# Causal attention between two mixture-of-experts layers

A Trainium2 kernel in Tile, and a series of changes to it. Each change is traced through the code, then its result is given.

Eight batches of 1024 rows pass through a mixture-of-experts layer, causal attention and a second mixture-of-experts layer, with normalisation, and with residuals in the `xs` tiles. A main loop of 24 periods runs dense expert matmuls on TensorE; each period has 18 slots, `U0` to `U8` and `D0` to `D8`, and `at` hangs attention, routing and sorting work on them. For the first four batches the second layer is done in two sorted chunks: rows are scattered by expert into a DRAM tile, `Rows` pushes them through one expert per 128-row tile into `results`, and each row then gathers its four outcomes and adds them to its residual. Under `tc.manual_schedule()` every engine's stream follows the code, and tracked dependencies and pool slots produce the waits between engines. Most loads and stores leave on `nc.sync`; scatters and gathers leave on `nc.gpsimd`.

## The inputs

The reference program's inputs, by name, type and shape:

~~~text
L0_attn_x: float32 [8, 1024, 128]
L0_attn_w_q: float32 [128, 128]
L0_attn_w_k: float32 [128, 128]
L0_attn_w_v: float32 [128, 128]
L0_ffn_input_ids: int32 [2, 64]
L0_ffn_gate_w: float32 [16, 128]
L0_ffn_gate_b: float32 [16]
L0_ffn_w13: float32 [16, 128, 128]
L0_ffn_w2: float32 [16, 128, 64]
L0_ffn_w13_s: float32 [128, 128]
L0_ffn_w2_s: float32 [128, 64]
~~~

## The kernel

This version passes the check below.

~~~python
import math
from contextlib import ExitStack
import concourse.bass as bass
import concourse.tile as tile
from concourse import mybir
from concourse.ap import dram_disjoint_views
from concourse.masks import make_causal_mask, make_identity, make_upper_triangular
from concourse._compat import with_exitstack
F32 = mybir.dt.float32
I32 = mybir.dt.int32
AF = mybir.ActivationFunctionType
ALU = mybir.AluOpType
AX = mybir.AxisListType
PSUM = bass.MemoryType.PSUM
P = 128
TOPK = 4
ROUTE_SCALE = 2.5
LN_EPS = 1e-5
TAKEN = 3.0e38
PAD = -3.0e38
MASKED = -1.0e30
@with_exitstack
def kernel_body(
    ctx: ExitStack,
    tc: tile.TileContext,
    x: bass.AP,
    w_qkv: bass.AP,
    gate_w: bass.AP,
    gate_b: bass.AP,
    w_gate: bass.AP,
    w_up: bass.AP,
    w_sh: bass.AP,
    w_down: bass.AP,
    w_sh_down: bass.AP,
    rope: bass.AP,
    w_table: bass.AP,
    out: bass.AP,
):
    nc = tc.nc
    B, S, D = x.shape
    E = gate_w.shape[1]
    I = w_sh_down.shape[0]
    NT = S // P
    GT = 4
    NG = NT // GT
    W = GT * P
    EI = E * I
    NP = EI // P
    SCALE = 1.0 / math.sqrt(D)
    assert D == P and 2 * I == P and NG == 2 and B == 8
    const = ctx.enter_context(tc.tile_pool(name="const", bufs=1))
    xpool = ctx.enter_context(tc.tile_pool(name="xpool", bufs=5))
    sort = ctx.enter_context(tc.tile_pool(name="sort", bufs=2))
    store = ctx.enter_context(tc.tile_pool(name="store", bufs=1, space=bass.MemoryType.DRAM))
    ln = ctx.enter_context(tc.tile_pool(name="ln", bufs=2))
    small = ctx.enter_context(tc.tile_pool(name="small", bufs=2))
    work = ctx.enter_context(tc.tile_pool(name="work", bufs=3))
    big = ctx.enter_context(tc.tile_pool(name="big", bufs=2))
    att = ctx.enter_context(tc.tile_pool(name="att", bufs=2))
    dram = ctx.enter_context(tc.tile_pool(name="dram", bufs=3, space=bass.MemoryType.DRAM))
    ps_all = ctx.enter_context(tc.tile_pool(name="ps_all", bufs=1, space=PSUM))
    psum = ps_all.tile([P, 8 * W], F32, name="psum")
    def bank(i, n=1):
        return psum[:, i * W : (i + n) * W]
    held = {n: set() for n in range(8)}
    by_age = [6, 7, 1, 2, 3, 4, 5]
    now = [-1]
    def other_bank():
        for n in by_age:
            free = not held[n] & {now[0] - 1, now[0], now[0] + 1} and now[0] >= 0
            if n > 5 or free:
                by_age.remove(n)
                by_age.append(n)
                return bank(n)
    def tiles_of(ap):
        return ap.rearrange("p (j q) -> p j q", q=P)
    ident = const.tile([P, P], F32, name="ident")
    make_identity(nc, ident)
    causal = const.tile([P, P], F32, name="causal")
    make_causal_mask(nc, causal, MASKED)
    neg_half = const.tile([P, GT], F32, name="neg_half")
    nc.gpsimd.memset(neg_half, -0.5)
    biased = []
    for n in range(4):
        bi = const.tile([P, GT, E + TOPK], F32, name=f"biased{n}")
        nc.gpsimd.memset(bi[:, :, E:], PAD)
        biased.append(bi)
    tri = const.tile([P, P], F32, name="tri")
    make_upper_triangular(nc, tri, 1.0, diag=False)
    ones = const.tile([P, P], F32, name="ones")
    nc.gpsimd.memset(ones, 1.0)
    CB = 2
    CT = CB * NT
    NS = CT * TOPK + E
    counts_i = const.tile([P, CT], I32, name="counts_i")
    nc.gpsimd.iota(counts_i, pattern=[[P, CT]], base=0, channel_multiplier=0)
    number_i = const.tile([P, 1], I32, name="number_i")
    nc.gpsimd.iota(number_i, pattern=[[0, 1]], base=0, channel_multiplier=1)
    counts = const.tile([P, CT], F32, name="counts")
    nc.gpsimd.tensor_copy(counts, counts_i)
    number = const.tile([P, 1], F32, name="number")
    nc.gpsimd.tensor_copy(number, number_i)
    LEAD = 8
    sums = []
    for n in range(2):
        sm = const.tile([P, LEAD + CT, E], F32, name=f"sums{n}")
        nc.gpsimd.memset(sm[:, :LEAD, :], 0.0)
        es = const.tile([P, LEAD + E], F32, name=f"esums{n}")
        nc.gpsimd.memset(es[:, :LEAD], 0.0)
        sums.append((sm, es))
    zeros = sums[0][0][:, :LEAD, :].rearrange("p t e -> p (t e)")
    ctx.enter_context(tc.manual_schedule())
    xs, mvs = [None] * B, {}
    def load_x(b, g):
        if g == 0:
            xs[b] = xpool.tile([P, NT, D], F32, tag="x", name=f"x{b}")
        tiles = slice(g * GT, (g + 1) * GT)
        nc.sync.dma_start(
            out=xs[b][:, tiles, :], in_=x[b].rearrange("(t p) d -> p t d", p=P)[:, tiles, :]
        )
    load_x(0, 0)
    SW = P // GT
    gw = const.tile([P, SW], F32, name="gw")
    nc.vector.memset(gw[:, E:], 0.0)
    nc.scalar.dma_start(out=gw[:, :E], in_=gate_w)
    gb = const.tile([P, E], F32, name="gb")
    nc.scalar.dma_start(out=gb, in_=gate_b.broadcast_to([P, E]))
    ws = const.tile([P, 2 * I], F32, name="ws")
    nc.scalar.dma_start(out=ws, in_=w_sh)
    wg = const.tile([P, EI], F32, name="wg")
    wu = const.tile([P, EI], F32, name="wu")
    for n in range(2):
        cols = slice(n * EI // 2, (n + 1) * EI // 2)
        nc.scalar.dma_start(out=wg[:, cols], in_=w_gate[:, cols])
        nc.scalar.dma_start(out=wu[:, cols], in_=w_up[:, cols])
    load_x(0, 1)
    load_x(1, 0)
    wd = const.tile([P, NP, D], F32, name="wd")
    nc.sync.dma_start(out=wd, in_=w_down.rearrange("(n p) d -> p n d", p=P))
    wsd = const.tile([P, 2, D], F32, name="wsd")
    for n in range(2):
        rows = slice(n * I, (n + 1) * I)
        nc.vector.memset(wsd[rows, 1 - n, :], 0.0)
        nc.sync.dma_start(out=wsd[rows, n, :], in_=w_sh_down)
    wqkv = const.tile([P, 3, D], F32, name="wqkv")
    cs = const.tile([P, 2, S], F32, name="cs")
    for n in range(19):
        nc.tensor.matmul(bank(2)[:, :P], ident, ident, start=True, stop=True)
    def stats(key, b, tiles):
        if key not in mvs:
            mvs[key] = small.tile([P, NT, 2], F32, tag="mv", name=f"mv_{key}", bufs=16)
        for t in tiles:
            st = small.tile([P, 6], F32, tag="st", name=f"st_{key}_{t}", bufs=3)
            nc.vector.bn_stats(st, xs[b][:, t, :])
            nc.vector.bn_aggr(mvs[key][:, t, :], st)
    def deviation(key, g):
        tiles = slice(g * GT, (g + 1) * GT)
        rstd = small.tile([P, GT], F32, tag="rstd", name=f"rs_{key}_{g}", bufs=6)
        nc.vector.tensor_scalar(rstd, mvs[key][:, tiles, 1], LN_EPS, None, ALU.add)
        nc.gpsimd.tensor_tensor(rstd, rstd, neg_half, ALU.pow)
        return rstd
    def normed(key, b, g, rstd, tag="xn", bufs=3):
        xn = ln.tile([P, GT, D], F32, tag=tag, name=f"xn_{key}_{g}", bufs=bufs)
        for j in range(GT):
            t = g * GT + j
            nc.vector.tensor_scalar(
                xn[:, j, :], xs[b][:, t, :], mvs[key][:, t, 0:1], rstd[:, j : j + 1],
                ALU.subtract, ALU.mult,
            )
        return xn
    def transposed(key, g, xn, hT):
        pt = other_bank()
        for j in range(GT):
            nc.tensor.transpose(tiles_of(pt)[:, j, :], xn[:, j, :], ident)
        nc.scalar.copy(hT, pt)
    class Group:
        chunk = None
        def __init__(self, layer, b, g, n):
            self.layer, self.b, self.g, self.n = layer, b, g, n
            self.nm = f"{layer}_{b}_{g}"
            self.key = f"f{layer}_{b}"
        def norm_a(self):
            self.rstd = deviation(self.key, self.g)
        def norm_b(self):
            self.xn = normed(self.key, self.b, self.g, self.rstd)
        def turn(self):
            self.hT = ln.tile([P, W], F32, tag="hT", name=f"hT_{self.nm}")
            transposed(self.key, self.g, self.xn, self.hT)
        def route_a(self):
            lt = other_bank()[:, :P]
            for j in range(GT):
                nc.tensor.matmul(
                    lt[j * SW : (j + 1) * SW, :], gw, self.hT[:, j * P : (j + 1) * P],
                    start=True, stop=True, tile_position=(0, j * SW),
                )
            self.lt = small.tile([P, P], F32, tag="lt", name=f"lt_{self.nm}", bufs=1)
            nc.scalar.copy(self.lt, lt)
        def route_b(self):
            self.lg = other_bank()[:, :P]
            nc.tensor.transpose(self.lg, self.lt, ident)
        def score(self):
            self.sc = small.tile([P, GT, E], F32, tag="sc", name=f"sc_{self.nm}")
            lg = self.lg.rearrange("p (j e) -> p j e", e=SW)[:, :, :E]
            nc.scalar.activation(self.sc, lg, AF.Exp, scale=-1.0)
        def top_a(self):
            nc.vector.tensor_scalar(self.sc, self.sc, 1.0, None, ALU.add)
            nc.vector.reciprocal(self.sc, self.sc)
            self.bi = biased[self.n % 2 + (2 if self.chunk else 0)]
            nc.vector.tensor_tensor(
                self.bi[:, :, :E], self.sc, gb.unsqueeze(1).broadcast_to([P, GT, E]), ALU.add
            )
            self.m8 = small.tile([P, GT, 8], F32, tag="m8", name=f"m8_{self.nm}")
            for j in range(GT):
                nc.vector.max(self.m8[:, j, :], self.bi[:, j, :E])
            nc.vector.memset(self.m8[:, :, TOPK:], PAD)
        def top_b(self):
            self.rp = small.tile([P, GT, E + TOPK], F32, tag="rp", name=f"rp_{self.nm}")
            for j in range(GT):
                nc.vector.match_replace(
                    self.rp[:, j, :], self.m8[:, j, :], self.bi[:, j, :], TAKEN
                )
        def top_c(self):
            sel = small.tile([P, GT, E], F32, tag="sel", name=f"sel_{self.nm}")
            nc.vector.tensor_tensor(sel, self.rp[:, :, :E], self.bi[:, :, :E], ALU.not_equal)
            nc.vector.tensor_tensor(sel, sel, self.sc, ALU.mult)
            tot = small.tile([P, GT], F32, tag="tot", name=f"tot_{self.nm}", bufs=3)
            nc.vector.tensor_reduce(tot, sel, AX.X, ALU.add)
            nc.vector.reciprocal(tot, tot)
            self.comb = small.tile([P, E, GT], F32, tag="comb", name=f"comb_{self.nm}")
            nc.vector.scalar_tensor_tensor(
                self.comb.rearrange("p e t -> p t e"), sel, ROUTE_SCALE,
                tot.unsqueeze(2).broadcast_to([P, GT, E]), ALU.mult, ALU.mult,
            )
        def spread(self):
            n = E * GT
            ct = other_bank()[:, :P]
            nc.tensor.transpose(ct[:n, :], self.comb.rearrange("p e t -> p (e t)"), ident)
            cT = small.tile([P, P], F32, tag="cT", name=f"cT_{self.nm}", bufs=1)
            nc.scalar.copy(cT[:n, :], ct[:n, :])
            cd = dram.tile([E, W], F32, tag="cd", name=f"cd_{self.nm}")
            nc.sync.dma_start(out=cd.rearrange("e (t p) -> (e t) p", p=P), in_=cT[:n, :])
            self.pairs = cd.rearrange("(n h) s -> h n s", h=2)
            self.cb = [None] * 2
        def load_weights(self, half, parts=1):
            N = NP // 2
            cb = big.tile([P, N, W], F32, tag="cb", name=f"cb_{self.nm}_{half}")
            self.cb[half] = cb
            for q in range(parts):
                ns = slice(q * N // parts, (q + 1) * N // parts)
                src = slice(half * N + ns.start, half * N + ns.stop)
                for h in range(2):
                    nc.sync.dma_start(
                        out=cb[h * I : (h + 1) * I, ns, :],
                        in_=self.pairs[h, src, :].unsqueeze(0).broadcast_to([I, N // parts, W]),
                    )
        def gate(self, k):
            units = slice(k * P, (k + 1) * P)
            nc.tensor.matmul(
                bank(2 * (k % 2) + 1), wg[:, units], self.hT, start=True, stop=True
            )
        def up(self, k):
            if k == 0:
                self.hidT = big.tile([P, NP, W], F32, tag="hidT", name=f"hidT_{self.nm}", bufs=1)
            nm = f"{self.nm}_{k}"
            units = slice(k * P, (k + 1) * P)
            g_ps, u_ps = bank(2 * (k % 2) + 1), bank(2 * (k % 2))
            if self.n > 0 or k > 0:
                self.gate(k)
            nc.tensor.matmul(u_ps, wu[:, units], self.hT, start=True, stop=True)
            sg = work.tile([P, W], F32, tag="sg", name=f"sg_{nm}")
            nc.scalar.activation(sg, g_ps, AF.Silu)
            hid = self.hidT[:, k, :]
            nc.vector.tensor_tensor(hid, u_ps, sg, ALU.mult)
        def weigh(self, k):
            hid = self.hidT[:, k, :]
            cb = self.cb[2 * k // NP][:, k % (NP // 2), :]
            engine = nc.vector if self.n >= NPER - 4 and k % 2 else nc.gpsimd
            engine.tensor_tensor(hid, hid, cb, ALU.mult)
        def y_of(self, j):
            return bank(0 if self.n < NPER - 1 or j < GT // 2 else 1)[:, j * P : (j + 1) * P]
        def down(self, k, tiles=range(GT)):
            for j in tiles:
                nc.tensor.matmul(
                    self.y_of(j), self.hidT[:, k, j * P : (j + 1) * P], wd[:, k, :],
                    start=(k == 0 and self.n == 0 and j == tiles[0]),
                    stop=(k == NP - 1 and j == tiles[-1]),
                )
        def down_shared(self, tiles=range(GT)):
            for j in tiles:
                nc.tensor.matmul(
                    self.y_of(j), self.sh[:, j * P : (j + 1) * P], wsd[:, self.n % 2, :],
                    start=(self.n > 0 and j == tiles[0]), stop=False,
                )
        def add(self, tiles=range(GT), queue=nc.sync):
            n = 0 if tiles[0] == 0 else 1
            y = tiles_of(bank(n))[:, tiles[0] : tiles[-1] + 1, :]
            ts = slice(self.g * GT + tiles[0], self.g * GT + tiles[-1] + 1)
            xg = xs[self.b][:, ts, :]
            nc.vector.scalar_tensor_tensor(xg, y, 0.5, xg, ALU.mult, ALU.add)
            if self.layer == 1:
                queue.dma_start(
                    out=out[self.b].rearrange("(t p) d -> p t d", p=P)[:, ts, :], in_=xg
                )
    class Shared:
        def __init__(self, pair):
            self.pair = pair
        def up(self):
            self.h = work.tile([P, W], F32, tag="sh", name=f"sh_{self.pair[0].nm}", bufs=1)
            for n, gr in enumerate(self.pair):
                s_ps = other_bank()
                nc.tensor.matmul(s_ps, ws, gr.hT, start=True, stop=True)
                ss = work.tile([P, W], F32, tag="sg", name=f"ss_{gr.nm}")
                nc.scalar.activation(ss[I:, :], s_ps[:I, :], AF.Silu)
                nc.vector.tensor_tensor(
                    self.h[n * I : (n + 1) * I, :], s_ps[I:, :], ss[I:, :], ALU.mult
                )
                gr.sh = self.h
    class SortedGroup(Group):
        def __init__(self, layer, b, g, n, chunk):
            super().__init__(layer, b, g, n)
            self.chunk = chunk
            self.tiles = slice(n * GT, (n + 1) * GT)
            self.got = {}
        def norm_b(self):
            self.xn = normed(self.key, self.b, self.g, self.rstd, "xnc", CB * NG + 2)
        def turn(self):
            self.hT = ln.tile([P, W], F32, tag="hTs", name=f"hT_{self.nm}", bufs=3)
            transposed(self.key, self.g, self.xn, self.hT)
        def top_c(self):
            chosen = self.chunk.chosen[:, self.tiles, :]
            nc.vector.tensor_tensor(chosen, self.rp[:, :, :E], self.bi[:, :, :E], ALU.not_equal)
            sel = small.tile([P, GT, E], F32, tag="sel", name=f"sel_{self.nm}")
            nc.vector.tensor_tensor(sel, chosen, self.sc, ALU.mult)
            tot = small.tile([P, GT], F32, tag="tot", name=f"tot_{self.nm}", bufs=3)
            nc.vector.tensor_reduce(tot, sel, AX.X, ALU.add)
            nc.vector.reciprocal(tot, tot)
            nc.vector.scalar_tensor_tensor(
                self.chunk.comb[:, self.tiles, :], sel, 0.5 * ROUTE_SCALE,
                tot.unsqueeze(2).broadcast_to([P, GT, E]), ALU.mult, ALU.mult,
            )
        def shared_up(self):
            p = other_bank()
            nc.tensor.matmul(p, ws, self.hT, start=True, stop=True)
            ss = work.tile([P, W], F32, tag="sg", name=f"ss_{self.nm}")
            nc.scalar.activation(ss[I:, :], p[:I, :], AF.Silu)
            self.h = work.tile([P, W], F32, tag="hs", name=f"sh_{self.nm}", bufs=2)
            nc.vector.tensor_tensor(self.h[:I, :], p[I:, :], ss[I:, :], ALU.mult)
        def shared(self):
            y = other_bank()
            for j in range(GT):
                cols = slice(j * P, (j + 1) * P)
                nc.tensor.matmul(
                    y[:, cols], self.h[:I, cols], wsd[:I, 0, :], start=True, stop=True
                )
            tiles = slice(self.g * GT, (self.g + 1) * GT)
            xg = xs[self.b][:, tiles, :]
            nc.vector.scalar_tensor_tensor(xg, tiles_of(y), 0.5, xg, ALU.mult, ALU.add)
            self.kept = dram.tile([P, GT, D], F32, tag="kept", name=f"kept_{self.nm}", bufs=8)
            nc.sync.dma_start(out=self.kept, in_=xg)
        def fetch(self):
            self.x = sort.tile([P, GT, D], F32, tag="xr", name=f"xr_{self.nm}", bufs=1)
            nc.sync.dma_start(out=self.x, in_=self.kept)
        def gather(self, j, k):
            if k == 0:
                self.got[j] = sort.tile([P, TOPK, D], F32, tag="got", name=f"got_{self.nm}_{j}")
            t = self.n * GT + j
            nc.gpsimd.indirect_dma_start(
                out=self.got[j][:, k, :], out_offset=None, in_=self.chunk.results,
                in_offset=bass.IndirectOffsetOnAxis(ap=self.chunk.place[:, t, k : k + 1], axis=0),
            )
        def gathered(self, j):
            t = self.n * GT + j
            xt = self.x[:, j, :]
            for k in range(TOPK):
                nc.vector.scalar_tensor_tensor(
                    xt, self.got[j][:, k, :], self.chunk.weight[:, t, k : k + 1], xt,
                    ALU.mult, ALU.add,
                )
            if j == GT - 1:
                tiles = slice(self.g * GT, (self.g + 1) * GT)
                nc.sync.dma_start(
                    out=out[self.b].rearrange("(t p) d -> p t d", p=P)[:, tiles, :], in_=self.x
                )
    class Chunk:
        def __init__(self, n, layer, batches):
            self.n = n
            self.groups = [
                SortedGroup(layer, b, g, NG * m + g, self)
                for m, b in enumerate(batches) for g in range(NG)
            ]
            self.rows = store.tile([NS * P, D], F32, name=f"rows{n}")
            self.views = dram_disjoint_views(self.rows, CT * TOPK)
            self.results = store.tile([NS * P, D], F32, name=f"results{n}")
        def clear(self, part, parts):
            n = NS * P // parts
            nc.sync.dma_start(
                out=self.rows[part * n : (part + 1) * n, :].rearrange("(p a) d -> p a d", p=P),
                in_=zeros.unsqueeze(1).broadcast_to([P, n // P, D]),
            )
        def begin(self):
            n = self.n
            self.chosen = sort.tile([P, CT, E], F32, tag="chosen", name=f"chosen{n}", bufs=1)
            self.comb = sort.tile([P, CT, E], F32, tag="combc", name=f"combc{n}", bufs=1)
        def sums_of(self, k, steps, first):
            for m, d in enumerate(steps):
                a, b = sums[m % 2][k], sums[(m + 1) % 2][k]
                n = a.shape[1] - LEAD
                nc.vector.tensor_tensor(
                    b[:, LEAD:], a[:, LEAD:], a[:, LEAD - d : LEAD - d + n], ALU.add
                )
            return sums[len(steps) % 2][k]
        def count(self):
            flat = self.chosen.rearrange("p t e -> p (t e)")
            pk = other_bank()
            n = CT * E
            nc.tensor.matmul(pk[:, :n], ones, flat, start=True, stop=True)
            nc.tensor.matmul(pk[:, n : 2 * n], tri, flat, start=True, stop=True)
            nc.vector.tensor_copy(
                sums[0][0][:, LEAD:, :], pk[:, :n].rearrange("p (t e) -> p t e", e=E)
            )
            at = self.at = sort.tile([P, CT, E], F32, tag="at", name=f"at{self.n}", bufs=1)
            run_ = self.sums_of(0, (1, 2, 4, 8), None)
            nc.vector.tensor_tensor(
                at, pk[:, n : 2 * n].rearrange("p (t e) -> p t e", e=E),
                run_[:, LEAD - 1 : LEAD - 1 + CT, :], ALU.add,
            )
            tot = run_[:, LEAD + CT - 1, :]
            above = work.tile([P, E, CT], F32, tag="sg", name=f"above{self.n}")
            nc.vector.tensor_tensor(
                above, tot.unsqueeze(2).broadcast_to([P, E, CT]),
                counts.unsqueeze(1).broadcast_to([P, E, CT]), ALU.is_gt,
            )
            nc.vector.tensor_reduce(sums[0][1][:, LEAD:], above, AX.X, ALU.add)
            ends = self.ends = self.sums_of(1, (1, 2, 4, 8), None)
            base = small.tile([P, E], F32, tag="base", name=f"base{self.n}", bufs=1)
            nc.vector.tensor_scalar(
                base, ends[:, LEAD - 1 : LEAD - 1 + E], float(P), 1.0, ALU.mult, ALU.add
            )
            upto = small.tile([P, E], F32, tag="upto", name=f"upto{self.n}", bufs=1)
            nc.vector.tensor_scalar(upto, ends[:, LEAD:], number, None, ALU.is_le)
            owner = small.tile([P, 1], F32, tag="owner", name=f"owner{self.n}", bufs=1)
            nc.vector.tensor_reduce(owner, upto, AX.X, ALU.add)
            self.owners = small.tile([P, SW], F32, tag="owners", name=f"ows{self.n}", bufs=1)
            nc.vector.tensor_scalar(
                self.owners, owner.broadcast_to([P, SW]), E - 1.0, None, ALU.min
            )
            nc.vector.tensor_tensor(
                at, at, base.unsqueeze(1).broadcast_to([P, CT, E]), ALU.add
            )
            nc.vector.tensor_tensor(at, at, self.chosen, ALU.mult)
        def places(self):
            self.top = sort.tile([P, CT, 8], F32, tag="top8", name=f"top8_{self.n}")
            for t in range(CT):
                nc.vector.max(self.top[:, t, :], self.at[:, t, :])
            self.place = sort.tile([P, CT, TOPK], I32, tag="place", name=f"place{self.n}")
            nc.vector.tensor_scalar(
                self.place, self.top[:, :, :TOPK], -1.0, None, ALU.add
            )
            op = other_bank()[:SW, :P]
            nc.tensor.matmul(op, self.owners, ident, start=True, stop=True)
            self.owner = sort.tile([1, P], I32, tag="owner", name=f"owner_i{self.n}")
            nc.vector.tensor_scalar(self.owner, op[:1, :], float(D), None, ALU.mult)
        def weights(self, m):
            if m == 0:
                self.weight = sort.tile([P, CT, TOPK], F32, tag="wk", name=f"wk{self.n}")
            tiles = slice(m * GT, (m + 1) * GT)
            eq = work.tile([P, GT, TOPK, E], F32, tag="sg", name=f"eq{self.n}_{m}")
            shape = [P, GT, TOPK, E]
            nc.vector.tensor_tensor(
                eq, self.at[:, tiles, :].unsqueeze(2).broadcast_to(shape),
                self.top[:, tiles, :TOPK].unsqueeze(3).broadcast_to(shape), ALU.is_equal,
            )
            nc.vector.tensor_tensor(
                eq, eq, self.comb[:, tiles, :].unsqueeze(2).broadcast_to(shape), ALU.mult
            )
            nc.vector.tensor_reduce(self.weight[:, tiles, :], eq, AX.X, ALU.add)
        def scatter(self, t, k):
            nc.gpsimd.indirect_dma_start(
                out=self.views[t * TOPK + k],
                out_offset=bass.IndirectOffsetOnAxis(ap=self.place[:, t, k : k + 1], axis=0),
                in_=self.groups[t // GT].xn[:, t % GT, :], in_offset=None,
            )
    class Rows:
        def __init__(self, chunk, i):
            self.chunk, self.i, self.nm = chunk, i, f"{chunk.n}_{i}"
        def load(self):
            self.x = []
            for h in range(2):
                q = 2 * self.i + h
                x = sort.tile([P, GT, D], F32, tag="xs", name=f"xs{self.nm}_{h}")
                nc.sync.dma_start(
                    out=x,
                    in_=self.chunk.rows[q * W : (q + 1) * W, :].rearrange("(t p) d -> p t d", p=P),
                )
                self.x.append(x)
        def load_experts(self):
            self.w = []
            for h in range(2):
                q = 2 * self.i + h
                w = sort.tile([P, GT, 2 * D], F32, tag="wt", name=f"wt{self.nm}_{h}", bufs=4)
                _, rows = nc.values_load_multi_w_load_instructions(
                    self.chunk.owner[0:1, q * GT : (q + 1) * GT], engines=[mybir.EngineType.SP],
                    min_val=0, max_val=(E - 1) * D,
                    skip_runtime_bounds_check_because="the owner is held below the number of experts",
                )
                for j, row in enumerate(rows):
                    nc.sync.dma_start(out=w[:, j, :], in_=w_table[bass.ds(row, D), :])
                self.w.append(w)
        def turn(self):
            self.hT = []
            for h in range(2):
                hT = ln.tile([P, W], F32, tag="hTs", name=f"hTs{self.nm}_{h}", bufs=3)
                pt = other_bank()
                for j in range(GT):
                    nc.tensor.transpose(tiles_of(pt)[:, j, :], self.x[h][:, j, :], ident)
                (nc.scalar.copy, nc.vector.tensor_copy)[h](hT, pt)
                self.hT.append(hT)
        def up(self):
            self.h = work.tile([P, W], F32, tag="hs", name=f"hs{self.nm}", bufs=2)
            for h in range(2):
                p = other_bank()
                for j in range(GT):
                    cols = slice(j * P, (j + 1) * P)
                    nc.tensor.matmul(
                        p[:, cols], self.w[h][:, j, :D], self.hT[h][:, cols], start=True, stop=True
                    )
                ss = work.tile([P, W], F32, tag="sg", name=f"sq{self.nm}_{h}")
                nc.scalar.activation(ss[I:, :], p[:I, :], AF.Silu)
                nc.vector.tensor_tensor(
                    self.h[h * I : (h + 1) * I, :], p[I:, :], ss[I:, :], ALU.mult
                )
        def down(self):
            ps = [other_bank(), other_bank()]
            for j in range(GT):
                for h in range(2):
                    rows, cols = slice(h * I, (h + 1) * I), slice(j * P, (j + 1) * P)
                    nc.tensor.matmul(
                        ps[h][:, cols], self.h[rows, cols], self.w[h][rows, j, D:],
                        start=True, stop=True, tile_position=(h * I, 0),
                    )
            for h in range(2):
                q = 2 * self.i + h
                y = sort.tile([P, GT, D], F32, tag="ysb", name=f"ysb{self.nm}_{h}", bufs=2)
                (nc.scalar.copy, nc.vector.tensor_copy)[h](y, tiles_of(ps[h]))
                nc.scalar.dma_start(
                    out=self.chunk.results[q * W : (q + 1) * W, :].rearrange(
                        "(t p) d -> p t d", p=P
                    ),
                    in_=y,
                )
    class Heads:
        def __init__(self, b):
            self.b, self.key = b, f"a{b}"
        def deviations(self):
            self.rstd = [deviation(self.key, g) for g in range(NG)]
            b = self.b
            self.q = att.tile([P, S], F32, tag="q", name=f"q_{b}")
            self.k = att.tile([P, S], F32, tag="k", name=f"k_{b}")
            self.v = att.tile([P, NT, D], F32, tag="v", name=f"v_{b}")
            self.rl = small.tile([P, NT], F32, tag="rl", name=f"rl_{b}", bufs=3)
            self.hT = ln.tile([P, S], F32, tag="hTa", name=f"hT_{self.key}", bufs=1)
            self.xn = [None] * NG
        def norm(self, g):
            self.xn[g] = normed(self.key, self.b, g, self.rstd[g])
        def turn(self, g):
            transposed(self.key, g, self.xn[g], self.hT[:, g * W : (g + 1) * W])
        def project(self, w, g):
            nm = f"{'qk'[w]}_{self.b}_{g}"
            r = (self.q, self.k)[w]
            cols = slice(g * W, (g + 1) * W)
            p = other_bank()
            nc.tensor.matmul(p, wqkv[:, w, :], self.hT[:, cols], start=True, stop=True)
            H = D // 2
            other = work.tile([P, W], F32, tag="sg", name=f"o_{nm}")
            nc.scalar.copy(other[:H, :], p[H:, :])
            nc.scalar.copy(other[H:, :], p[:H, :])
            nc.vector.tensor_tensor(r[:, cols], p, cs[:, 0, cols], ALU.mult)
            nc.gpsimd.tensor_tensor(other, other, cs[:, 1, cols], ALU.mult)
            nc.gpsimd.tensor_tensor(r[:, cols], r[:, cols], other, ALU.add)
        def values(self, g):
            pv = tiles_of(other_bank())
            for j in range(GT):
                t = g * GT + j
                nc.tensor.matmul(
                    pv[:, j, :], self.hT[:, t * P : (t + 1) * P], wqkv[:, 2, :],
                    start=True, stop=True,
                )
            nc.scalar.copy(self.v[:, g * GT : (g + 1) * GT, :], pv)
    class Query:
        def __init__(self, heads, i):
            self.h, self.i, self.b = heads, i, heads.b
            self.nm = f"{heads.b}_{i}"
        def scores(self, first):
            h, i = self.h, self.i
            width = self.width = (i + 1) * P
            s = self.s = bank(first, 2)
            for c in range(0, width, W):
                e = min(c + W, width)
                nc.tensor.matmul(
                    s[:, c:e], h.q[:, i * P : width], h.k[:, c:e], start=True, stop=True
                )
            diag = s[:, i * P : width]
            nc.vector.tensor_tensor(diag, diag, causal, ALU.add)
            top = self.top = small.tile([P, 1], F32, tag="top", name=f"top_{self.nm}", bufs=4)
            nc.vector.tensor_reduce(top, s[:, :width], AX.X, ALU.max)
            nc.vector.tensor_scalar(top, top, -SCALE, None, ALU.mult)
        def exp(self):
            self.pr = att.tile([P, S], F32, tag="pr", name=f"pr_{self.nm}")
            nc.scalar.activation(
                self.pr[:, : self.width], self.s[:, : self.width], AF.Exp, bias=self.top,
                scale=SCALE, accum_out=self.h.rl[:, self.i : self.i + 1],
            )
        def turn(self, half):
            if half == 0:
                self.prT = att.tile([P, NT, P], F32, tag="prT", name=f"prT_{self.nm}")
                rl = self.h.rl[:, self.i : self.i + 1]
                nc.vector.reciprocal(rl, rl)
            k = half * GT
            n = min(GT, self.i + 1 - k)
            if n <= 0:
                return
            tp = tiles_of(other_bank())
            for j in range(n):
                nc.tensor.transpose(
                    tp[:, j, :], self.pr[:, (k + j) * P : (k + j + 1) * P], ident
                )
            if half == 0:
                nc.scalar.copy(self.prT[:, k : k + n, :], tp[:, :n, :])
            else:
                nc.vector.tensor_copy(self.prT[:, k : k + n, :], tp[:, :n, :])
        def attend(self):
            i = self.i
            o = other_bank()[:, :D]
            for j in range(i + 1):
                nc.tensor.matmul(
                    o, self.prT[:, j, :], self.h.v[:, j, :], start=(j == 0), stop=(j == i)
                )
            xt = xs[self.b][:, i, :]
            nc.vector.scalar_tensor_tensor(
                xt, o, self.h.rl[:, i : i + 1], xt, ALU.mult, ALU.add
            )
            stats(f"f1_{self.b}", self.b, [i])
    SCATTER = (58, 50)
    GATHER = ((18 * 16 + 11, 50), (18 * 19 + 8, 58))
    SORTED = 2 * CB
    order = [(0, b) for b in range(B)] + [(1, b) for b in range(SORTED, B)]
    NPER = NG * len(order)
    groups = [
        Group(layer, b, g, 2 * n + g) for n, (layer, b) in enumerate(order) for g in range(NG)
    ]
    heads = [Heads(b) for b in range(B)]
    chunks = [Chunk(n, 1, range(n * CB, (n + 1) * CB)) for n in range(SORTED // CB)]
    jobs = {}
    def at(p, slot, *fs):
        jobs.setdefault((p, slot), []).extend(fs)
    slots = [f"U{k}" for k in range(NP + 1)] + [f"D{k}" for k in range(NP + 1)]
    def when(p, slot):
        return p * len(slots) + slots.index(slot)
    def place_of(n):
        return n // len(slots), slots[n % len(slots)]
    def hold(banks, first, last):
        for n in banks:
            held[n] |= set(range(when(*first), when(*last) + 1))
    hold((1,), (NPER - 1, "D0"), (NPER - 1, "D8"))
    for p in range(NPER):
        hold((0,), (p, "U1"), (p, "D8"))
        hold((1,), (p, "U1"), (p, "U8"))
        hold((2, 3), (p, "U1"), (p, "D1"))
    turn_of = {(gr.layer, gr.b, gr.g): p for p, gr in enumerate(groups)}
    starts, done = {}, {}
    for n in range(B * NT):
        b, i, p = n // NT, n % NT, 3 + n // 4
        starts.setdefault(b, p)
        q = Query(heads[b], i)
        s, first, e, t0, t1, a = (
            ((p, "U2"), 4, (p, "U4"), (p, "U6"), (p, "U7"), (p, "D0")),
            ((p, "U6"), 4, (p, "U8"), (p, "D2"), (p, "D3"), (p, "D5")),
            ((p, "D2"), 2, (p, "D4"), (p, "D7"), (p, "D8"), (p + 1, "U1")),
            ((p, "D5"), 4, (p, "D7"), (p + 1, "U2"), (p + 1, "U3"), (p + 1, "U5")),
        )[n % 4]
        at(*s, lambda q=q, first=first: q.scores(first))
        hold((first, first + 1), s, e)
        at(*e, q.exp)
        at(*t0, lambda q=q: q.turn(0))
        at(*t1, lambda q=q: q.turn(1))
        at(*a, q.attend)
        done[b, i] = when(*a)
    for b in range(B):
        h, st = heads[b], starts[b]
        p = st - 1
        assert when(turn_of[0, b, 1] + 1, "U7") < when(p, "U8")
        at(p, "U8", h.deviations)
        at(p, "D0", lambda h=h: h.norm(0))
        at(p, "D2", lambda h=h: h.norm(1))
        at(p, "D3", lambda h=h: h.turn(0))
        at(p, "D5", lambda h=h: h.turn(1))
        for w in range(2):
            at(p, ("D6", "D7")[w], lambda h=h, w=w: h.project(w, 0))
            at(st, ("U4", "U5")[w], lambda h=h, w=w: h.project(w, 1))
        at(p, "D8", lambda h=h: h.values(0))
        at(st, "U6", lambda h=h: h.values(1))
    for p, gr in enumerate(groups):
        steps = (
            gr.norm_a, gr.norm_b, gr.turn, gr.route_a, gr.route_b, gr.score, gr.top_a, gr.top_b,
            gr.top_c, gr.spread, lambda gr=gr: gr.load_weights(0), lambda gr=gr: gr.load_weights(1),
        )
        if p == 1:
            steps = steps[1:]
            places = [(0, s) for s in ("U3", "U5", "U6", "U8", "D0", "D1", "D2", "D3", "D4", "D5", "D6")]
        else:
            places = [(p - 2, s) for s in ("U5", "D1", "D4", "D5", "D7", "D7", "D8", "D8")]
            places += [(p - 1, "U1"), (p - 1, "U3"), (p - 1, "U6"), (p - 1, "D3")]
        if p > 0:
            for f, place in zip(steps, places):
                at(*place, f)
        if gr.layer == 1:
            for t in range(gr.g * GT, (gr.g + 1) * GT):
                assert done[gr.b, t] < when(p - 2, "U5")
        if p % 2 == 0:
            pair = Shared(groups[p : p + 2])
            if p == 0:
                at(0, "D0", pair.up)
                at(0, "D3", gr.down_shared)
            else:
                jobs[p, "U0"] = [pair.up] + jobs.get((p, "U0"), [])
        if gr.layer == 0:
            t = gr.g * GT
            for s in ("U5", "U7"):
                at(p + 1, s, lambda b=gr.b, t=t: stats(f"a{b}", b, (t, t + 1)))
                t += 2
    PER = len(slots)
    for c, chunk in enumerate(chunks):
        first = 5 + 4 * c
        at(first, "U6", chunk.begin)
        for m, gr in enumerate(chunk.groups):
            p = first + m
            for t in range(gr.g * GT, (gr.g + 1) * GT):
                assert done[gr.b, t] < when(p, "U6"), (gr.b, t)
            steps = (
                gr.norm_a, gr.norm_b, gr.turn, gr.route_a, gr.shared_up, gr.route_b, gr.score,
                gr.shared, gr.top_a, gr.top_b, gr.top_c,
            )
            places = ("U6", "U7", "D0", "D1", "D2", "D3", "D3", "D4", "D4", "D5", "D6")
            for f, s in zip(steps, places):
                at(p, s, f)
        p = first + 3
        at(p, "D7", chunk.count)
        at(p, "D8", chunk.places)
        for m in range(CB * NG):
            at(p + 1, f"U{m + 3}", lambda chunk=chunk, m=m: chunk.weights(m))
        for n in range(10):
            at(first - 4 + n // 3, f"D{n % 3 + 2}", lambda chunk=chunk, n=n: chunk.clear(n, 10))
        n0 = when(p + 1, "U0")
        for n in range(CT * TOPK):
            at(*place_of(n0 + n * SCATTER[c] // 64), lambda chunk=chunk, n=n: chunk.scatter(n // TOPK, n % TOPK))
        n1 = n0 + SCATTER[c] + 3
        for i in range(NS // 8):
            r = Rows(chunk, i)
            m = n1 + 3 + 4 * i
            at(*place_of(m - 5), r.load_experts)
            at(*place_of(m - 3), r.load)
            at(*place_of(m), r.turn)
            at(*place_of(m + 1), r.up)
            at(*place_of(m + 3), r.down)
        n2 = max(n1 + 3 + 4 * (NS // 8) + 1, GATHER[c][0])
        for m, gr in enumerate(chunk.groups):
            for j in range(GT):
                for k in range(TOPK):
                    n = (m * GT + j) * TOPK + k
                    if j == 0 and k == 2:
                        at(*place_of(n2 + n * GATHER[c][1] // 64), gr.fetch)
                    at(
                        *place_of(n2 + n * GATHER[c][1] // 64),
                        lambda gr=gr, j=j, k=k: gr.gather(j, k),
                    )
                at(
                    *place_of(n2 + n * GATHER[c][1] // 64 + 2),
                    lambda gr=gr, j=j: gr.gathered(j),
                )
    for b in range(2, B):
        p = turn_of[0, b, 0]
        for g in range(NG):
            at(p - 3, "D2", lambda b=b, g=g: load_x(b, g))
            at(
                p + g - 3, "D8" if g == 0 else "D6",
                lambda b=b, g=g: stats(f"f0_{b}", b, range(g * GT, (g + 1) * GT)),
            )
    at(0, "U4", lambda: stats("f0_1", 1, range(GT)))
    at(0, "D6", lambda: stats("f0_1", 1, range(GT, NT)))
    def load_attention():
        nc.sync.dma_start(out=wqkv, in_=w_qkv)
        nc.sync.dma_start(out=cs, in_=rope)
    def run(p, slot):
        now[0] = when(p, slot)
        for f in jobs.pop((p, slot), []):
            f()
    gr = groups[0]
    stats("f0_0", 0, range(GT))
    gr.norm_a()
    gr.norm_b()
    gr.turn()
    gr.route_a()
    gr.gate(0)
    gr.route_b()
    gr.score()
    gr.top_a()
    gr.top_b()
    gr.top_c()
    jobs[0, "U2"] = [
        lambda: gr0.spread(), lambda: gr0.load_weights(0, 2), lambda: gr0.load_weights(1, 2), lambda: stats("f0_0", 0, range(GT, NT)), groups[1].norm_a,
        lambda: load_x(1, 1), load_attention, lambda: gr0.weigh(0),
    ] + jobs.get((0, "U2"), [])
    gr0 = gr
    for p, gr in enumerate(groups):
        run(p, "U0")
        for k in range(NP):
            gr.up(k)
            if p == 0 and k < 2:
                run(p, f"U{k + 1}")
                if k == 1:
                    gr.weigh(k)
            else:
                gr.weigh(k)
                run(p, f"U{k + 1}")
        if p == NPER - 1:
            for tiles, queue in ((range(GT // 2), nc.scalar), (range(GT // 2, GT), nc.sync)):
                gr.down_shared(tiles)
                for k in range(NP):
                    gr.down(k, tiles)
                gr.add(tiles, queue)
            break
        if p > 0:
            gr.down_shared()
        for k in range(NP + 1):
            if k < NP:
                gr.down(k)
            if k == NP - 1:
                gr.add()
            run(p, f"D{k}")
    for p in (NPER, NPER + 1):
        for slot in slots:
            run(p, slot)
    assert not jobs, sorted(jobs)
def kernel(
    L0_attn_x,
    L0_attn_w_q,
    L0_attn_w_k,
    L0_attn_w_v,
    L0_ffn_input_ids,
    L0_ffn_gate_w,
    L0_ffn_gate_b,
    L0_ffn_w13,
    L0_ffn_w2,
    L0_ffn_w13_s,
    L0_ffn_w2_s,
):
    import numpy as np
    import concourse.bacc as bacc
    from concourse.bass_utils import run_bass_kernel_spmd
    x = np.asarray(L0_attn_x)
    B, S, D = x.shape
    E, I2, _ = L0_ffn_w13.shape
    I = I2 // 2
    def transposed(w):
        return np.ascontiguousarray(np.asarray(w).T)
    def halves(w):
        w = np.asarray(w)
        return np.concatenate([w[0::2], w[1::2]], axis=0)
    w_qkv = np.stack(
        [transposed(halves(L0_attn_w_q)), transposed(halves(L0_attn_w_k)), transposed(L0_attn_w_v)],
        axis=1,
    )
    w13 = np.asarray(L0_ffn_w13)
    w2t = np.asarray(L0_ffn_w2).transpose(0, 2, 1)
    i = np.arange(D // 2, dtype=np.float32)
    theta = np.power(np.float32(10000.0), np.float32(-2.0) * (i - np.float32(1.0)) / np.float32(D))
    angle = np.arange(S, dtype=np.float32)[None, :] * theta[:, None]
    cos, sin = np.cos(angle), np.sin(angle)
    rope = np.stack(
        [np.concatenate([cos, cos], axis=0), np.concatenate([sin, -sin], axis=0)], axis=1
    )
    arrays = {
        "x": x,
        "w_qkv": w_qkv,
        "gate_w": transposed(L0_ffn_gate_w),
        "gate_b": np.asarray(L0_ffn_gate_b).reshape(1, E),
        "w_gate": transposed(w13[:, :I].reshape(E * I, D)),
        "w_up": transposed(w13[:, I:].reshape(E * I, D)),
        "w_sh": transposed(L0_ffn_w13_s),
        "w_down": np.asarray(L0_ffn_w2).transpose(0, 2, 1).reshape(E * I, D),
        "w_sh_down": transposed(L0_ffn_w2_s),
        "rope": rope,
        "w_table": np.concatenate(
            [w13.transpose(0, 2, 1)] + [np.concatenate([w2t, w2t], axis=1)], axis=2
        ).reshape(E * D, 2 * D),
    }
    arrays = {f"in_{name}": np.ascontiguousarray(a) for name, a in arrays.items()}
    nc = bacc.Bacc("TRN2", target_bir_lowering=False, num_devices=1)
    args = [
        nc.dram_tensor(name, a.shape, mybir.dt.from_np(a.dtype), kind="ExternalInput").ap()
        for name, a in arrays.items()
    ]
    args.append(nc.dram_tensor("out_x", x.shape, F32, kind="ExternalOutput").ap())
    with tile.TileContext(nc) as tc:
        kernel_body(tc, *args)
    r = run_bass_kernel_spmd(nc, [arrays], core_ids=[0])
    return r.results[0]["out_x"]
~~~

## The check

Each version is built for the chip and then run in the instruction-level simulator with its race detector on. The run must end, and the outputs must be finite and agree with the reference within bounds. A version can fail by a data race (a PSUM bank conflict among them), a semaphore race, a deadlock, NaN or inf, wrong values, a read of memory that it has not written, or a refusal by the build. The simulator fills memory that was never written with NaN and refuses most reads of bytes that still belong to an earlier tile. Tile gives a tile its slot at its first write; tiles of one tag take their slots in the order in which the code first writes them, while other ready work may be reordered; a deadlock over slots is found when the kernel is built.

## Change 1, to the kernel above

~~~diff
--- before.py
+++ after.py
@@ -542,7 +542,7 @@
                 q = 2 * self.i + h
                 y = sort.tile([P, GT, D], F32, tag="ysb", name=f"ysb{self.nm}_{h}", bufs=2)
                 (nc.scalar.copy, nc.vector.tensor_copy)[h](y, tiles_of(ps[h]))
-                nc.scalar.dma_start(
+                nc.sync.dma_start(
                     out=self.chunk.results[q * W : (q + 1) * W, :].rearrange(
                         "(t p) d -> p t d", p=P
                     ),
~~~

The DMA in `Rows.down` that stores `y` into `chunk.results` is issued from `nc.sync` instead of `nc.scalar`. Two things are to be checked: whether each `ysb` store can complete without anything queued behind it on `nc.sync`, including the `xs` and `wt` loads, and whether every `gather` from `chunk.results` waits for all the stores into it.

Each store waits for its copy into `y`, on Scalar for `h = 0` and Vector for `h = 1`, and the copy waits for the matmuls of `down`. For one `Rows`, `load_experts` is at m - 5, `load` at m - 3 and the store at m + 3, so the loads that feed it are ahead of it on `nc.sync`. Its `ysb` slot, once reused, is freed by a store at least four slots earlier. Behind it, `Rows` i + 2 loads `wt` at m + 3, listed after this `down`, and `xs` at m + 5, after the `turn` at m + 4. The first chunk's refetches at 313, 325 and 338 wait for output stores issued earlier, at 312, 325 and 337. Every wait points backward in the code.

Ten `Rows` make 20 stores of 512 rows, all 10,240 rows of `results`. The last leave at slots 265 and 329; the first gathers are at 299 and 350. `in_=self.chunk.results` covers the whole tile, so each gather depends on all 20. The Trainium skill, "DMA: Bandwidth & Descriptors", says the full semaphore count means landed data, on any queue.

Verdict: it passes the check.

Result: the version passed the check.

## Change 2, on top of change 1

~~~diff
--- before.py
+++ after.py
@@ -320,7 +320,6 @@
             super().__init__(layer, b, g, n)
             self.chunk = chunk
             self.tiles = slice(n * GT, (n + 1) * GT)
-            self.got = {}
         def norm_b(self):
             self.xn = normed(self.key, self.b, self.g, self.rstd, "xnc", CB * NG + 2)
         def turn(self):
@@ -358,29 +357,32 @@
             self.kept = dram.tile([P, GT, D], F32, tag="kept", name=f"kept_{self.nm}", bufs=8)
             nc.sync.dma_start(out=self.kept, in_=xg)
         def fetch(self):
+            print("FETCH", self.nm, now[0])
             self.x = sort.tile([P, GT, D], F32, tag="xr", name=f"xr_{self.nm}", bufs=1)
             nc.sync.dma_start(out=self.x, in_=self.kept)
         def gather(self, j, k):
             if k == 0:
-                self.got[j] = sort.tile([P, TOPK, D], F32, tag="got", name=f"got_{self.nm}_{j}")
+                self.got = sort.tile([P, TOPK, D], F32, tag="got", name=f"got_{self.nm}_{j}")
             t = self.n * GT + j
             nc.gpsimd.indirect_dma_start(
-                out=self.got[j][:, k, :], out_offset=None, in_=self.chunk.results,
+                out=self.got[:, k, :], out_offset=None, in_=self.chunk.results,
                 in_offset=bass.IndirectOffsetOnAxis(ap=self.chunk.place[:, t, k : k + 1], axis=0),
             )
         def gathered(self, j):
             t = self.n * GT + j
             xt = self.x[:, j, :]
+            print("GATHERED", self.nm, j, now[0])
             for k in range(TOPK):
                 nc.vector.scalar_tensor_tensor(
-                    xt, self.got[j][:, k, :], self.chunk.weight[:, t, k : k + 1], xt,
+                    xt, self.got[:, k, :], self.chunk.weight[:, t, k : k + 1], xt,
                     ALU.mult, ALU.add,
                 )
             if j == GT - 1:
                 tiles = slice(self.g * GT, (self.g + 1) * GT)
-                nc.sync.dma_start(
+                i_ = nc.sync.dma_start(
                     out=out[self.b].rearrange("(t p) d -> p t d", p=P)[:, tiles, :], in_=self.x
                 )
+                print("STORE", self.nm, i_.ins.name if hasattr(i_,'ins') else i_)
     class Chunk:
         def __init__(self, n, layer, batches):
             self.n = n
@@ -484,7 +486,7 @@
         def __init__(self, chunk, i):
             self.chunk, self.i, self.nm = chunk, i, f"{chunk.n}_{i}"
         def load(self):
-            self.x = []
+            self.x, self.w = [], []
             for h in range(2):
                 q = 2 * self.i + h
                 x = sort.tile([P, GT, D], F32, tag="xs", name=f"xs{self.nm}_{h}")
@@ -492,11 +494,6 @@
                     out=x,
                     in_=self.chunk.rows[q * W : (q + 1) * W, :].rearrange("(t p) d -> p t d", p=P),
                 )
-                self.x.append(x)
-        def load_experts(self):
-            self.w = []
-            for h in range(2):
-                q = 2 * self.i + h
                 w = sort.tile([P, GT, 2 * D], F32, tag="wt", name=f"wt{self.nm}_{h}", bufs=4)
                 _, rows = nc.values_load_multi_w_load_instructions(
                     self.chunk.owner[0:1, q * GT : (q + 1) * GT], engines=[mybir.EngineType.SP],
@@ -505,6 +502,7 @@
                 )
                 for j, row in enumerate(rows):
                     nc.sync.dma_start(out=w[:, j, :], in_=w_table[bass.ds(row, D), :])
+                self.x.append(x)
                 self.w.append(w)
         def turn(self):
             self.hT = []
@@ -641,7 +639,7 @@
             )
             stats(f"f1_{self.b}", self.b, [i])
     SCATTER = (58, 50)
-    GATHER = ((18 * 16 + 11, 50), (18 * 19 + 8, 58))
+    GATHER = ((18 * 16 + 11, 50), (18 * 19, 62))
     SORTED = 2 * CB
     order = [(0, b) for b in range(B)] + [(1, b) for b in range(SORTED, B)]
     NPER = NG * len(order)
@@ -756,13 +754,12 @@
         n1 = n0 + SCATTER[c] + 3
         for i in range(NS // 8):
             r = Rows(chunk, i)
-            m = n1 + 3 + 4 * i
-            at(*place_of(m - 5), r.load_experts)
+            m = n1 + 3 + 3 * i
             at(*place_of(m - 3), r.load)
             at(*place_of(m), r.turn)
             at(*place_of(m + 1), r.up)
             at(*place_of(m + 3), r.down)
-        n2 = max(n1 + 3 + 4 * (NS // 8) + 1, GATHER[c][0])
+        n2 = max(n1 + 3 + 3 * (NS // 8) + 2, GATHER[c][0])
         for m, gr in enumerate(chunk.groups):
             for j in range(GT):
                 for k in range(TOPK):
@@ -774,7 +771,7 @@
                         lambda gr=gr, j=j, k=k: gr.gather(j, k),
                     )
                 at(
-                    *place_of(n2 + n * GATHER[c][1] // 64 + 2),
+                    *place_of(n2 + (n + 3) * GATHER[c][1] // 64 + 1),
                     lambda gr=gr, j=j: gr.gathered(j),
                 )
     for b in range(2, B):
~~~

The change keeps one `self.got` per group, moves `gathered` later, merges the expert loads into `Rows.load`, spaces `Rows` three slots apart, retimes the second chunk's gathers and adds prints. Two things are to be checked: whether `self.got` names row tile `j`'s buffer when `gathered(j)` runs, and whether the single `xr` slot's last reader is issued before the next `fetch`.

`gather(j, 0)` rebinds `self.got`. In the first chunk, with `n2` = 299, gathers 4 and 5 fall at slot 302 and gather 6 at 303, all for row tile 1. `gathered(0)` is at 299 + 6 * 50 // 64 + 1 = 304, listed ahead of gather 7 in that slot. It therefore reads row tile 1's buffer, with `k = 3` unwritten. That fault shows only when the program is simulated.

The last reader of `xr` is the output store in `gathered(3)`. For group `1_0_0` it is at 299 + 18 * 50 // 64 + 1 = 314. The next group's `fetch` goes with gather 18, at 299 + 14 = 313, and `xr` has `bufs=1`. The Trainium skill, "DMA: Bandwidth & Descriptors", says the issuing sequencer holds a DMA's wait. Sync stops at the fetch until the store frees the slot, and that store is behind it on `nc.sync`. The second chunk's `Rows` 7 also stores at 314, so both `ysb` slots stay taken and `Rows` 8 at 317 has none. The build finds this deadlock before any simulation.

Verdict: it deadlocks.

Result: the version deadlocked.

~~~text
DeadlockException: Deadlock detected!
Tile xr_1_0_1_7568 (needed by I-7569, InstDMACopy from kernel.py::362) is waiting for a slot of tag 'xr' of pool 'sort' (bufs=1); all of that tag's slots are held by xr_1_0_0_6961.
Tile ysb1_8_0_7728 (needed by I-7729, InstTensorCopy from kernel.py::542) is waiting for a slot of tag 'ysb' of pool 'sort' (bufs=2); all of that tag's slots are held by ysb1_7_0_7601, ysb1_7_1_7604.
If the tiles on a line above must be live at the same time, raise bufs= for their tag or give some of them another tag.
  line 901, in kernel: with tile.TileContext(nc) as tc:
~~~

## Change 3, to the kernel above

~~~diff
--- before.py
+++ after.py
@@ -150,7 +150,7 @@
         if key not in mvs:
             mvs[key] = small.tile([P, NT, 2], F32, tag="mv", name=f"mv_{key}", bufs=16)
         for t in tiles:
-            st = small.tile([P, 6], F32, tag="st", name=f"st_{key}_{t}", bufs=3)
+            st = small.tile([P, 6], F32, tag="st", name=f"st_{key}_{t}", bufs=6)
             nc.vector.bn_stats(st, xs[b][:, t, :])
             nc.vector.bn_aggr(mvs[key][:, t, :], st)
     def deviation(key, g):
@@ -223,7 +223,7 @@
             sel = small.tile([P, GT, E], F32, tag="sel", name=f"sel_{self.nm}")
             nc.vector.tensor_tensor(sel, self.rp[:, :, :E], self.bi[:, :, :E], ALU.not_equal)
             nc.vector.tensor_tensor(sel, sel, self.sc, ALU.mult)
-            tot = small.tile([P, GT], F32, tag="tot", name=f"tot_{self.nm}", bufs=3)
+            tot = small.tile([P, GT], F32, tag="tot", name=f"tot_{self.nm}", bufs=6)
             nc.vector.tensor_reduce(tot, sel, AX.X, ALU.add)
             nc.vector.reciprocal(tot, tot)
             self.comb = small.tile([P, E, GT], F32, tag="comb", name=f"comb_{self.nm}")
~~~

The change raises `bufs` from 3 to 6 for the `st` tiles in `stats` and for the `tot` tile in `Group.top_c`. Two things are to be checked: whether the pool `small` accepts tag `tot` at `bufs=6` here and at `bufs=3` in `SortedGroup.top_c`, and whether SBUF has room for the added `st` and `tot` slots.

Tag `tot` of pool `small` is requested at two lines. `Group.top_c` now asks for `bufs=6`; `SortedGroup.top_c`, which overrides it, still asks for `bufs=3`. Tiles of one tag share one set of `bufs` slots, so the tag can have only one count. `gr.top_c()` for `groups[0]`, a plain `Group`, runs before the main loop and sets six. The first chunk has `first = 5 + 4 * c` = 5, and its first group runs `top_c` in period 5 at `D6`. That request brings three to a tag that already has six, so the pool refuses it while the kernel is still being traced.

An `st` tile holds 24 bytes per partition and a `tot` tile 16, each padded to 32. Three more slots of each come to 192 bytes. The printed SBUF tiles add up to 212,064 bytes of about 212,800, so the space is there, and `st` is requested at a single line. Only the two counts for `tot` disagree, and that ends the build.

Verdict: the build refuses it.

Result: the version was refused by the build.

~~~text
AssertionError: In a pool, same tags must have the same bufs, align_bytes and offset, but bufs 3 != 6 or align_bytes 32 != 32 or offset None != None for tot
  line 905, in kernel: kernel_body(tc, *args)
  line 839, in kernel_body: run(p, f"D{k}")
  line 796, in run: f()
  line 334, in top_c: tot = small.tile([P, GT], F32, tag="tot", name=f"tot_{self.nm}", bufs=3)
~~~

## Change 4, to the kernel above

~~~diff
--- before.py
+++ after.py
@@ -601,7 +601,7 @@
                 )
             diag = s[:, i * P : width]
             nc.vector.tensor_tensor(diag, diag, causal, ALU.add)
-            top = self.top = small.tile([P, 1], F32, tag="top", name=f"top_{self.nm}", bufs=4)
+            top = self.top = small.tile([P, 1], F32, tag="top", name=f"top_{self.nm}", bufs=6)
             nc.vector.tensor_reduce(top, s[:, :width], AX.X, ALU.max)
             nc.vector.tensor_scalar(top, top, -SCALE, None, ALU.mult)
         def exp(self):
@@ -641,7 +641,7 @@
             )
             stats(f"f1_{self.b}", self.b, [i])
     SCATTER = (58, 50)
-    GATHER = ((18 * 16 + 11, 50), (18 * 19 + 8, 58))
+    GATHER = ((18 * 16 + 11, 50), (18 * 19, 62))
     SORTED = 2 * CB
     order = [(0, b) for b in range(B)] + [(1, b) for b in range(SORTED, B)]
     NPER = NG * len(order)
~~~

The change gives `top` six buffers instead of four, and in `GATHER` starts the second chunk's gathers eight slots earlier, spread over 62 slots instead of 58. Two things are to be checked: whether the first chunk's last `gathered` and output store precede the second chunk's first `fetch` into the single `xr` slot, and whether the two `got` slots suffice where the chunks meet.

A period has 18 slots, so `18 * 19` sets the second chunk's `n2` to 342, above its other bound of 331. The `fetch` for group `1_2_0` goes with gather 2, at 342 + 124 // 64 = 343. In the first chunk, group `1_1_1` has `gathered(2)` at 347, and `gathered(3)` with the output store at 350. The single `xr` slot is still theirs at 343. Sync waits at the fetch for a store that stands behind it on `nc.sync`.

At 342 both `1_1_1` row tile 2 and `1_2_0` row tile 0 begin to gather; `gathered(1)` of `1_1_1` at 343 frees the second of the two `got` slots. At 345 row tile 3 of `1_1_1` needs one. The slot of `1_2_0` is freed by its `gathered(0)` at 346, which reads the tile not yet fetched. The other is freed by `gathered(2)` at 347, behind it in Vector's FIFO. `gathered(3)` needs row tile 3, and `xr` needs `gathered(3)`: a deadlock. The two extra `top` slots, 64 bytes, play no part.

Verdict: it deadlocks.

Result: the version deadlocked.

~~~text
DeadlockException: Deadlock detected!
Tile xr_1_2_0_8287 (needed by I-8288, InstDMACopy from kernel.py::362) is waiting for a slot of tag 'xr' of pool 'sort' (bufs=1); all of that tag's slots are held by xr_1_1_1_8178.
Tile got_1_1_1_3_8330 (needed by I-8333, InstDMACopy from kernel.py::367) is waiting for a slot of tag 'got' of pool 'sort' (bufs=2); all of that tag's slots are held by got_1_1_1_2_8243, got_1_2_0_0_8247.
If the tiles on a line above must be live at the same time, raise bufs= for their tag or give some of them another tag.
  line 904, in kernel: with tile.TileContext(nc) as tc:
~~~

## Change 5, on top of change 1

~~~diff
--- before.py
+++ after.py
@@ -320,7 +320,6 @@
             super().__init__(layer, b, g, n)
             self.chunk = chunk
             self.tiles = slice(n * GT, (n + 1) * GT)
-            self.got = {}
         def norm_b(self):
             self.xn = normed(self.key, self.b, self.g, self.rstd, "xnc", CB * NG + 2)
         def turn(self):
@@ -362,10 +361,10 @@
             nc.sync.dma_start(out=self.x, in_=self.kept)
         def gather(self, j, k):
             if k == 0:
-                self.got[j] = sort.tile([P, TOPK, D], F32, tag="got", name=f"got_{self.nm}_{j}")
+                self.got = sort.tile([P, TOPK, D], F32, tag="got", name=f"got_{self.nm}_{j}")
             t = self.n * GT + j
             nc.gpsimd.indirect_dma_start(
-                out=self.got[j][:, k, :], out_offset=None, in_=self.chunk.results,
+                out=self.got[:, k, :], out_offset=None, in_=self.chunk.results,
                 in_offset=bass.IndirectOffsetOnAxis(ap=self.chunk.place[:, t, k : k + 1], axis=0),
             )
         def gathered(self, j):
@@ -373,7 +372,7 @@
             xt = self.x[:, j, :]
             for k in range(TOPK):
                 nc.vector.scalar_tensor_tensor(
-                    xt, self.got[j][:, k, :], self.chunk.weight[:, t, k : k + 1], xt,
+                    xt, self.got[:, k, :], self.chunk.weight[:, t, k : k + 1], xt,
                     ALU.mult, ALU.add,
                 )
             if j == GT - 1:
@@ -484,7 +483,7 @@
         def __init__(self, chunk, i):
             self.chunk, self.i, self.nm = chunk, i, f"{chunk.n}_{i}"
         def load(self):
-            self.x = []
+            self.x, self.w = [], []
             for h in range(2):
                 q = 2 * self.i + h
                 x = sort.tile([P, GT, D], F32, tag="xs", name=f"xs{self.nm}_{h}")
@@ -492,11 +491,6 @@
                     out=x,
                     in_=self.chunk.rows[q * W : (q + 1) * W, :].rearrange("(t p) d -> p t d", p=P),
                 )
-                self.x.append(x)
-        def load_experts(self):
-            self.w = []
-            for h in range(2):
-                q = 2 * self.i + h
                 w = sort.tile([P, GT, 2 * D], F32, tag="wt", name=f"wt{self.nm}_{h}", bufs=4)
                 _, rows = nc.values_load_multi_w_load_instructions(
                     self.chunk.owner[0:1, q * GT : (q + 1) * GT], engines=[mybir.EngineType.SP],
@@ -505,6 +499,7 @@
                 )
                 for j, row in enumerate(rows):
                     nc.sync.dma_start(out=w[:, j, :], in_=w_table[bass.ds(row, D), :])
+                self.x.append(x)
                 self.w.append(w)
         def turn(self):
             self.hT = []
@@ -641,7 +636,7 @@
             )
             stats(f"f1_{self.b}", self.b, [i])
     SCATTER = (58, 50)
-    GATHER = ((18 * 16 + 11, 50), (18 * 19 + 8, 58))
+    GATHER = ((18 * 16 + 11, 50), (18 * 19, 62))
     SORTED = 2 * CB
     order = [(0, b) for b in range(B)] + [(1, b) for b in range(SORTED, B)]
     NPER = NG * len(order)
@@ -756,13 +751,12 @@
         n1 = n0 + SCATTER[c] + 3
         for i in range(NS // 8):
             r = Rows(chunk, i)
-            m = n1 + 3 + 4 * i
-            at(*place_of(m - 5), r.load_experts)
+            m = n1 + 3 + 3 * i
             at(*place_of(m - 3), r.load)
             at(*place_of(m), r.turn)
             at(*place_of(m + 1), r.up)
             at(*place_of(m + 3), r.down)
-        n2 = max(n1 + 3 + 4 * (NS // 8) + 1, GATHER[c][0])
+        n2 = max(n1 + 3 + 3 * (NS // 8) + 2, GATHER[c][0])
         for m, gr in enumerate(chunk.groups):
             for j in range(GT):
                 for k in range(TOPK):
~~~

The change keeps one `self.got` per group instead of a dictionary, merges `load_experts` into `Rows.load`, spaces `Rows` three slots apart, and starts the second chunk's gathers earlier over 62 slots. Two things are to be checked: whether the second chunk's first `fetch` follows the last use of the single `xr` slot, and whether `self.got` is still tile `j`'s when `gathered(j)` runs.

The second chunk's `n1` is 234 + 50 + 3 = 287. With three slots per `Rows` its lower bound is 287 + 3 + 30 + 2 = 322, so `GATHER` decides and `n2` is 342. The `fetch` for group `1_2_0` goes with gather 2, at 342 + 124 // 64 = 343. The first chunk's group `1_1_1` issues `gathered(3)` and its output store at 299 + 63 * 50 // 64 + 2 = 350. `xr` has `bufs=1`, so the fetch holds Sync until that store frees the slot, and the store comes later in the same `nc.sync` stream. Vector closes a second circle: `gathered(0)` of `1_2_0` at 346 needs the fetched tile and stands ahead of `gathered(2)` at 347 and `gathered(3)` at 350. Neither engine can go on, and the kernel deadlocks.

In the first chunk gather 4, at 302 with gather 5, rebinds `self.got` to row tile 1's buffer. `gathered(0)` follows at 303, ahead of gather 6 in that slot and of gather 7 at 304, so it reads the wrong tile, half unwritten. This second fault needs a simulation; the deadlock is found earlier, at build.

Verdict: it deadlocks.

Result: the version deadlocked.

~~~text
DeadlockException: Deadlock detected!
Tile xr_1_2_0_8287 (needed by I-8288, InstDMACopy from kernel.py::361) is waiting for a slot of tag 'xr' of pool 'sort' (bufs=1); all of that tag's slots are held by xr_1_1_1_8178.
If the tiles on a line above must be live at the same time, raise bufs= for their tag or give some of them another tag.
  line 898, in kernel: with tile.TileContext(nc) as tc:
~~~

## Change 6, to the kernel above

~~~diff
--- before.py
+++ after.py
@@ -331,7 +331,7 @@
             nc.vector.tensor_tensor(chosen, self.rp[:, :, :E], self.bi[:, :, :E], ALU.not_equal)
             sel = small.tile([P, GT, E], F32, tag="sel", name=f"sel_{self.nm}")
             nc.vector.tensor_tensor(sel, chosen, self.sc, ALU.mult)
-            tot = small.tile([P, GT], F32, tag="tot", name=f"tot_{self.nm}", bufs=3)
+            tot = small.tile([P, GT], F32, tag="tot", name=f"tot_{self.nm}", bufs=6)
             nc.vector.tensor_reduce(tot, sel, AX.X, ALU.add)
             nc.vector.reciprocal(tot, tot)
             nc.vector.scalar_tensor_tensor(
@@ -362,10 +362,10 @@
             nc.sync.dma_start(out=self.x, in_=self.kept)
         def gather(self, j, k):
             if k == 0:
-                self.got[j] = sort.tile([P, TOPK, D], F32, tag="got", name=f"got_{self.nm}_{j}")
+                self.got = sort.tile([P, TOPK, D], F32, tag="got", name=f"got_{self.nm}_{j}")
             t = self.n * GT + j
             nc.gpsimd.indirect_dma_start(
-                out=self.got[j][:, k, :], out_offset=None, in_=self.chunk.results,
+                out=self.got[:, k, :], out_offset=None, in_=self.chunk.results,
                 in_offset=bass.IndirectOffsetOnAxis(ap=self.chunk.place[:, t, k : k + 1], axis=0),
             )
         def gathered(self, j):
~~~

The change gives `tot` in `SortedGroup.top_c` six buffers instead of three and makes `gather` assign and write `self.got` itself rather than `self.got[j]`. Two things are to be checked: whether tag `tot` may carry `bufs=6` here and `bufs=3` in `Group.top_c`, and whether `self.got[j][:, k, :]` in `gathered` addresses the tile that `gather` filled for `j`.

Pool `small` receives tag `tot` from two methods. `Group.top_c` asks for `bufs=3`, and `gr.top_c()` for `groups[0]` runs before the main loop, so three is set first. `SortedGroup.top_c` now asks for `bufs=6`. Tiles of one tag share one set of `bufs` slots, so the two requests must agree. For the first chunk `first` is 5, and its first group runs `top_c` in period 5 at `D6`, slot 5 * 18 + 15 = 105. There the pool meets six against three and refuses the tile.

`gather` binds `self.got` to one `[P, TOPK, D]` tile, replacing the dictionary made in `__init__`. `gathered` still reads `self.got[j][:, k, :]`. On a tile, `[j]` selects partition `j`, leaving two dimensions for three indices, so it no longer reaches the buffer filled for row tile `j`. This is a second fault. The first gather is traced at slot 299 and the first `gathered` at 303, long after slot 105, so the refusal over `tot` comes first and ends the build.

Verdict: the build refuses it.

Result: the version was refused by the build.

~~~text
AssertionError: In a pool, same tags must have the same bufs, align_bytes and offset, but bufs 6 != 3 or align_bytes 32 != 32 or offset None != None for tot
  line 905, in kernel: kernel_body(tc, *args)
  line 839, in kernel_body: run(p, f"D{k}")
  line 796, in run: f()
  line 334, in top_c: tot = small.tile([P, GT], F32, tag="tot", name=f"tot_{self.nm}", bufs=6)
~~~
